# A change to a kernel

A Trainium2 kernel in Tile for eight cores. Each change is traced through the code before it is run; then its result is given, and at the end why.

## The inputs

From the reference program:

~~~python
kernel_name = 'mk_macaron_d1_jaxref_r8_404431'
~~~

The reference program's inputs, by name, type and shape, before any split over the cores:

~~~text
L0_attn_x: bfloat16 [1, 1024, 256]
L0_attn_W_c: bfloat16 [256, 64]
L0_attn_W_cp: bfloat16 [256, 192]
L0_attn_W_qc: bfloat16 [192, 2048]
L0_attn_W_qr: bfloat16 [192, 1024]
L0_attn_W_kc: bfloat16 [64, 2048]
L0_attn_W_kr: bfloat16 [256, 64]
L0_attn_W_v: bfloat16 [64, 2048]
L0_attn_W_o: bfloat16 [2048, 256]
L0_attn_W_idx: bfloat16 [256, 1024]
L0_attn_W_gate: bfloat16 [256, 8]
L0_attn_W_sq: bfloat16 [128, 128]
L0_attn_W_sk: bfloat16 [128, 128]
L0_attn_W_sv: bfloat16 [128, 128]
L0_attn_W_iout: bfloat16 [128, 256]
L0_ffn_gate_w: bfloat16 [8, 256]
L0_ffn_expert_w: bfloat16 [8, 256, 256]
L0_ffn_expert_b: bfloat16 [8, 256]
~~~

## The kernel

This version passes the check below.

~~~python
import numpy as np
import ml_dtypes
import concourse.bass as bass
from concourse import mybir
G = [list(range(8))]
F32, BF, FH = mybir.dt.float32, mybir.dt.bfloat16, mybir.dt.float16
A = mybir.AluOpType
AF = mybir.ActivationFunctionType
AX = mybir.AxisListType
SCALE = 1.0 / np.sqrt(192.0)
NEG = -1.0e30
def input_shard_spec():
    cols = (None, ("core_a", "core_b", "hbm"))
    return {
        "L0_attn_W_qc": cols,
        "L0_attn_W_qr": cols,
        "L0_attn_W_kc": cols,
        "L0_attn_W_v": cols,
        "L0_attn_W_o": (("core_a", "core_b", "hbm"), None),
        "L0_attn_W_idx": cols,
    }
def _as32(a):
    return np.ascontiguousarray(a).view(np.float32)
def _tables():
    inv = 1.0 / 10000.0 ** (np.arange(0, 64, 2).astype(np.float32) / 64)
    fr = np.outer(np.arange(1024, dtype=np.float32), inv)
    cos, sin = np.cos(fr).astype(np.float32), np.sin(fr).astype(np.float32)
    cc = np.concatenate([cos, cos], 1)
    ss = np.concatenate([-sin, sin], 1)
    tab = np.zeros((8, 128, 264), np.float32)
    sel = np.zeros((8, 8, 128), np.float32)
    for r in range(8):
        t = 8 * np.arange(128) + r
        kt = np.zeros((128, 256), np.float16)
        kt[64:, 0:128] = cc[t].T * SCALE
        kt[64:, 128:256] = ss[t].T * SCALE
        tab[r, :, 0:128] = _as32(kt)
        tab[r, :, 128:192] = _as32(np.concatenate([cc[t], ss[t]], 1).astype(np.float16))
        q = 8 * (np.arange(128) % 16) + r
        key = 8 * (np.arange(128) % 16) + np.arange(128) // 16
        mask = np.where(key[None, :] > q[:, None], NEG, 0.0).astype(ml_dtypes.bfloat16)
        tab[r, :, 192:256] = _as32(mask)
        tab[r, :, 256:264] = 128 * np.arange(8)[None, :] + np.arange(128)[:, None]
        sel[r, r, :] = 1.0
    st = np.zeros((128, 128), np.float32)
    st[:, 0:64] = _as32(np.eye(128).astype(ml_dtypes.bfloat16))
    st[:, 64:128] = _as32(np.eye(128).astype(np.float16))
    return tab, sel, st
def kernel(tc, ins, outs):
    nc = tc.nc
    x = ins["L0_attn_x"]
    out = outs[0]
    tab_np, sel_np, st_np = _tables()
    tab_d = nc.inline_tensor(tab_np, name="tabs")
    st_d = nc.inline_tensor(st_np, name="statics")
    sel_d = nc.inline_tensor(sel_np, name="sels")
    with (
        tc.sbuf_pool(name="sb", bufs=1) as sb,
        tc.sbuf_pool(name="wk", bufs=3) as wk,
        tc.psum_pool(name="ps", bufs=2) as ps,
        tc.manual_schedule(),
    ):
        def psS():
            return ps.tile([128, 1024], F32, name="psS", tag="S", bufs=2)
        def psT(dt=FH):
            return ps.tile([128, 512 if dt == F32 else 1024], dt, name="psT", tag="T", bufs=2)
        def psO(dt=F32):
            return ps.tile([128, 512 if dt == F32 else 1024], dt, name="psO", tag="O", bufs=1)
        def psX(dt=F32):
            return ps.tile([128, 512 if dt == F32 else 1024], dt, name="psX", tag="X", bufs=1)
        nc.scalar.preload_act_table_set("natural_log_exp_and_others")
        we = sb.tile([128, 16, 256], BF, name="we")
        wev = ins["L0_ffn_expert_w"].rearrange("e (h o) d -> o (e h) d", h=2)
        def load_we(eng, j):
            eng.dma_start(out=we[:, 4 * j:4 * j + 4, :], in_=wev[:, 4 * j:4 * j + 4, :])
        xb = sb.tile([128, 256], BF, name="xb")
        xv = x[0].rearrange("(k r) d -> k r d", r=8)
        eb = sb.tile([8, 256], BF, name="eb")
        gw = sb.tile([8, 256], BF, name="gw")
        st = sb.tile([128, 128], F32, name="st")
        load_we(nc.sync, 0)
        nc.scalar.dma_start(out=st[:], in_=st_d[:, :])
        load_we(nc.scalar, 1)
        nc.scalar.dma_start(out=gw[:], in_=ins["L0_ffn_gate_w"][:, :])
        nc.scalar.dma_start(out=eb[:], in_=ins["L0_ffn_expert_b"][:, :])
        pid = nc.sync.partition_id()
        mine = bass.ds(pid, 1)
        nc.sync.dma_start(out=xb[:], in_=xv[:, mine, :].rearrange("k a d -> k (a d)"))
        load_we(nc.sync, 2)
        load_we(nc.sync, 3)
        wqc = sb.tile([96, 2, 2, 128], BF, name="wqc")
        nc.scalar.dma_start(out=wqc[:], in_=ins["L0_attn_W_qc"].rearrange("(c p) (g n) -> p c g n", p=96, g=2))
        wkv = sb.tile([64, 2, 2, 128], BF, name="wkv")
        for j, n in enumerate(("L0_attn_W_kc", "L0_attn_W_v")):
            nc.sync.dma_start(out=wkv[:, j], in_=ins[n].rearrange("p (g n) -> p g n", g=2))
        wqr = sb.tile([96, 2, 2, 64], BF, name="wqr")
        nc.sync.dma_start(out=wqr[:], in_=ins["L0_attn_W_qr"].rearrange("(c p) (g n) -> p c g n", p=96, g=2))
        wo = sb.tile([128, 2, 256], BF, name="wo")
        nc.sync.dma_start(out=wo[:], in_=ins["L0_attn_W_o"].rearrange("(g p) n -> p g n", p=128))
        tab = sb.tile([128, 264], F32, name="tab")
        nc.sync.dma_start(out=tab[:], in_=tab_d[mine].rearrange("a p c -> (a p) c"))
        selm = sb.tile([8, 128], F32, name="selm")
        nc.sync.dma_start(out=selm[:], in_=sel_d[mine].rearrange("a p c -> (a p) c"))
        wz = sb.tile([128, 512], BF, name="wz")
        nc.vector.memset(wz[:], 0.0)
        idb = st[:, 0:64].bitcast(BF)
        idh = st[:, 64:128].bitcast(FH)
        idf = sb.tile([128, 128], F32, name="idf")
        nc.gpsimd.tensor_copy(idf[:], idb)
        wk_in = sb.tile([128, 2, 128], BF, name="wk_in")
        nc.gpsimd.dma_start(out=wk_in[:, :, 0:64], in_=ins["L0_attn_W_c"].rearrange("(c p) n -> p c n", p=128))
        nc.gpsimd.dma_start(out=wk_in[:, :, 64:128], in_=ins["L0_attn_W_kr"].rearrange("(c p) n -> p c n", p=128))
        wcp = sb.tile([128, 2, 192], BF, name="wcp")
        nc.gpsimd.dma_start(out=wcp[:], in_=ins["L0_attn_W_cp"].rearrange("(c p) n -> p c n", p=128))
        wgt = sb.tile([128, 2, 8], BF, name="wgt")
        nc.gpsimd.dma_start(out=wgt[:], in_=ins["L0_attn_W_gate"].rearrange("(c p) n -> p c n", p=128))
        wio = sb.tile([128, 128], BF, name="wio")
        widx = sb.tile([128, 2, 128], BF, name="widx")
        wsss = sb.tile([128, 3, 128], BF, name="wsss")
        def late_loads():
            nc.gpsimd.dma_start(out=wio[:], in_=ins["L0_attn_W_iout"][:, 0:128])
            nc.gpsimd.dma_start(out=widx[:], in_=ins["L0_attn_W_idx"].rearrange("(c p) n -> p c n", p=128))
            for j, n in enumerate(("L0_attn_W_sq", "L0_attn_W_sk", "L0_attn_W_sv")):
                nc.gpsimd.dma_start(out=wsss[:, j, :], in_=ins[n][:, :])
        late_loads()
        tokid = tab[:, 256:264]
        ktab = tab[64:128, 0:128].bitcast(FH)
        qtab = tab[:, 128:192].bitcast(FH)
        qcos, qsin = qtab[:, 0:64], qtab[:, 64:128]
        maskb = tab[:, 192:256].bitcast(BF)
        ones128 = sb.tile([128, 128], BF, name="ones128")
        nc.vector.memset(ones128[:], 1.0)
        onesh = sb.tile([8, 128], FH, name="onesh")
        nc.vector.memset(onesh[:], 1.0)
        epst = sb.tile([128, 1], F32, name="epst")
        nc.vector.memset(epst[:], 1e-5)
        V = sb.tile([128, 8, 65], FH, name="V")
        pw = psO()
        def fill(k, n=512):
            for _ in range(k):
                nc.tensor.matmul(pw[:, 0:n], lhsT=wz[:, 0:128], rhs=wz[:, 0:n], start=True, stop=True)
        fill(5)
        fill(1, 256)
        def ln_stats(src, n):
            stats = sb.tile([128, 6], F32, name=f"stats{n}")
            nc.vector.bn_stats(out=stats[:], in_=src)
            mv = sb.tile([128, 2], F32, name=f"mv{n}")
            nc.vector.bn_aggr(out=mv[:], in_=stats[:])
            rstd = sb.tile([128, 1], F32, name=f"rstd{n}")
            nc.scalar.activation(out=rstd[:], in_=mv[:, 1:2], func=AF.Ln, bias=epst[:])
            nc.scalar.activation(out=rstd[:], in_=rstd[:], func=AF.Exp, scale=-0.5)
            return mv, rstd
        def ln_apply(dst, src, mv, rstd):
            nc.vector.tensor_scalar(out=dst, in0=src, scalar1=mv[:, 0:1], scalar2=rstd[:],
                                    op0=A.subtract, op1=A.mult)
        def tr2(src, n, dt=FH):
            p = psT(dt)
            for c in range(2):
                nc.tensor.transpose(p[:, c * 128:(c + 1) * 128], src[:, c * 128:(c + 1) * 128],
                                    idh if dt == FH else idb)
            t = sb.tile([128, 2, 128], dt, name=f"tr{n}")
            nc.vector.tensor_copy(t[:].rearrange("p c t -> p (c t)"), p[:, 0:256])
            return t
        def gating(L, r, n):
            m8 = sb.tile([128, 8], F32, name=f"m8{n}")
            nc.vector.max(out=m8[:], in_=L)
            nm = sb.tile([128, 1], F32, name=f"nm{n}")
            nc.vector.tensor_scalar(out=nm[:], in0=m8[:, 0:1], scalar1=r, scalar2=-1.0, op0=A.mult, op1=A.mult)
            E = sb.tile([128, 8], F32, name=f"E{n}")
            nc.scalar.activation(out=E[:], in_=L, func=AF.Exp, bias=nm[:], scale=r)
            def rest():
                wm = sb.tile([128, 8], F32, name=f"wm{n}")
                den = sb.tile([128, 1], F32, name=f"den{n}")
                nc.vector.scalar_tensor_tensor(out=wm[:], in0=L, scalar=m8[:, 1:2], in1=E[:],
                                               op0=A.is_ge, op1=A.mult, accum_out=den[:])
                nc.vector.reciprocal(out=den[:], in_=den[:])
                w = sb.tile([128, 8], F32, name=f"w{n}")
                nc.vector.tensor_scalar(out=w[:], in0=wm[:], scalar1=den[:], scalar2=0.5, op0=A.mult, op1=A.mult)
                return w
            return rest
        class Moe:
            def __init__(self, n):
                self.n = n
                self.ys = [psS(), None]
                self.t = sb.tile([128, 8, 256], FH, name=f"moet{n}")
                self.acc = psO()
            def src(self, e):
                if self.ys[(e % 4) // 2] is None:
                    self.ys[1] = psS()
                o = 512 * (e % 2) + 256 * (e // 4)
                return self.ys[(e % 4) // 2][:, o:o + 256]
            def dense(self, es, xT):
                for e in es:
                    for c in range(2):
                        nc.tensor.matmul(self.src(e), lhsT=xT[:, c, :], rhs=weT[:, c, 256 * e:256 * e + 256],
                                         start=(c == 0), stop=(c == 1))
            def wh(self, w):
                self.whs = sb.tile([128, 8], FH, name=f"wh{self.n}")
                nc.vector.tensor_copy(self.whs[:], w[:])
            def whT(self):
                p = psX(FH)
                nc.tensor.transpose(p[0:8, 0:128], self.whs[:], idh)
                self.whTs = sb.tile([8, 128], FH, name=f"whT{self.n}")
                nc.vector.tensor_copy(self.whTs[:], p[0:8, 0:128])
            def bias(self, start):
                nc.tensor.matmul(self.acc[:, 0:256], lhsT=self.whTs[:], rhs=eb[:], start=start, stop=False)
            def evac(self, es, w):
                for e in es:
                    if e % 2 == 0:
                        nc.vector.tensor_scalar(out=self.t[:, e, :], in0=self.src(e), scalar1=w[:, e:e + 1],
                                                scalar2=None, op0=A.mult)
                    else:
                        nc.scalar.activation(out=self.t[:, e, :], in_=self.src(e), func=AF.Copy, scale=w[:, e:e + 1])
            def sum(self, es):
                for e in es:
                    nc.tensor.matmul(self.acc[:, 0:256], lhsT=idh, rhs=self.t[:, e, :], start=False, stop=(e == 7))
        weT = sb.tile([128, 2, 2048], BF, name="weT")
        def tr_we(j, ps2):
            for c in range(2):
                for b in range(4):
                    nc.tensor.transpose(ps2[c][:, b * 128:(b + 1) * 128], we[:, 4 * j + b, c * 128:(c + 1) * 128], idb)
        def cp_we(j, c, ps2):
            if c == 0:
                nc.vector.tensor_copy(weT[:, 0, j * 512:(j + 1) * 512], ps2[0][:, 0:512])
            else:
                nc.scalar.copy(out=weT[:, 1, j * 512:(j + 1) * 512], in_=ps2[1][:, 0:512])
        t0 = (psT(BF), psT(BF))
        tr_we(0, t0)
        cp_we(0, 0, t0)
        cp_we(0, 1, t0)
        gwp = psX(BF)
        for c in range(2):
            nc.tensor.transpose(gwp[:, c * 8:(c + 1) * 8], gw[:, c * 128:(c + 1) * 128], idb[0:8, 0:8])
        gwT = sb.tile([128, 2, 8], BF, name="gwT")
        nc.vector.tensor_copy(gwT[:].rearrange("p c t -> p (c t)"), gwp[:, 0:16])
        mv1, r1 = ln_stats(xb[:], "1")
        xT0 = sb.tile([128, 2, 128], BF, name="xT0")
        px = psO(BF)
        for c in range(2):
            nc.tensor.transpose(px[:, c * 128:(c + 1) * 128], xb[:, c * 128:(c + 1) * 128], idb)
        nc.vector.tensor_copy(xT0[:].rearrange("p c t -> p (c t)"), px[:, 0:256])
        lg = psX()
        for c in range(2):
            nc.tensor.matmul(lg[:, 0:8], lhsT=ones128[:], rhs=gwT[:, c, :], start=(c == 0), stop=(c == 1))
        scr = ps.tile([128, 2, 1024], BF, name="scr", tag="S", bufs=2)
        t1 = (scr[:, 0], scr[:, 1])
        tr_we(1, t1)
        for c in range(2):
            nc.tensor.matmul(lg[:, 8:16], lhsT=xT0[:, c, :], rhs=gwT[:, c, :], start=(c == 0), stop=(c == 1))
        lgs = sb.tile([128, 8], F32, name="lgs")
        nc.vector.tensor_copy(lgs[:], lg[:, 0:8])
        nmu = sb.tile([128, 1], F32, name="nmu")
        nc.vector.tensor_scalar(out=nmu[:], in0=mv1[:, 0:1], scalar1=-1.0, scalar2=None, op0=A.mult)
        L1 = sb.tile([128, 8], F32, name="L1")
        nc.vector.scalar_tensor_tensor(out=L1[:], in0=lgs[:], scalar=nmu[:], in1=lg[:, 8:16],
                                       op0=A.mult, op1=A.add)
        xh1 = sb.tile([128, 256], FH, name="xh1")
        ln_apply(xh1[:], xb[:], mv1, r1)
        cp_we(1, 1, t1)
        px = psO(FH)
        for c in range(2):
            nc.tensor.transpose(px[:, c * 128:(c + 1) * 128], xh1[:, c * 128:(c + 1) * 128], idh)
        gate1 = gating(L1[:], r1[:], "1")
        xT1 = sb.tile([128, 2, 128], FH, name="xT1")
        nc.vector.tensor_copy(xT1[:].rearrange("p c t -> p (c t)"), px[:, 0:256])
        cp_we(1, 0, t1)
        t2 = (psT(BF), psT(BF))
        tr_we(2, t2)
        m1 = Moe("1")
        m1.dense((0, 1), xT1)
        cp_we(2, 0, t2)
        cp_we(2, 1, t2)
        w1 = gate1()
        t3 = (psT(BF), psT(BF))
        tr_we(3, t3)
        m1.dense((2, 3), xT1)
        cp_we(3, 0, t3)
        cp_we(3, 1, t3)
        m1.evac((0, 1, 2, 3), w1)
        m1.wh(w1)
        QWm = sb.tile([96, 2, 2, 128], FH, name="QWm")
        for c in range(2):
            nc.gpsimd.tensor_copy(
                QWm[:, c, :, 64:128].rearrange("p h (two j) -> p h two j", two=2),
                wqr[:, c].rearrange("p h (j two) -> p h two j", two=2))
        p = psT(BF)
        for g in range(2):
            for c in range(2):
                nc.tensor.transpose(p[:, (g * 2 + c) * 96:(g * 2 + c + 1) * 96], wqc[:, c, g, :], idb[0:96, 0:96])
        for g in range(2):
            for j in range(2):
                nc.tensor.transpose(p[:, 384 + (g * 2 + j) * 64:384 + (g * 2 + j + 1) * 64], wkv[:, j, g, :],
                                    idb[0:64, 0:64])
        wT = sb.tile([128, 768], BF, name="wT")
        nc.vector.tensor_copy(wT[:, 0:640], p[:, 0:640])
        m1.dense((4, 5), xT1)
        nc.tensor.matmul(m1.acc[:, 0:256], lhsT=idb, rhs=xb[:], start=True, stop=False)
        m1.whT()
        m1.dense((6, 7), xT1)
        m1.sum((0, 1, 2, 3))
        m1.bias(False)
        pa = psX()
        for g in range(2):
            for c in range(2):
                nc.tensor.matmul(pa[0:96, (c * 2 + g) * 64:(c * 2 + g + 1) * 64],
                                 lhsT=wT[:, (g * 2 + c) * 96:(g * 2 + c + 1) * 96],
                                 rhs=wT[:, 384 + g * 128:384 + g * 128 + 64], start=True, stop=True)
        m1.evac((4, 5, 6, 7), w1)
        nc.scalar.copy(out=QWm[:, :, :, 0:64], in_=pa[0:96, 0:256].rearrange("p (c h n) -> p c h n", c=2, h=2))
        m1.sum((4, 5, 6, 7))
        x1p = m1.acc[:, 0:256]
        wkx = sb.tile([128, 2, 192], BF, name="wkx")
        nc.gpsimd.tensor_copy(wkx[:, :, 0:64], wk_in[:, :, 0:64])
        wkr = wk_in[:, :, 64:128].rearrange("p c (j two) -> p c two j", two=2)
        nc.gpsimd.tensor_copy(wkx[:, :, 64:128].rearrange("p c (two j) -> p c two j", two=2), wkr)
        for u in range(2):
            nc.gpsimd.tensor_copy(wkx[:, :, 128 + 32 * u:160 + 32 * u], wkr[:, :, 1 - u, :])
        wg32 = sb.tile([128, 2, 8], F32, name="wg32")
        nc.gpsimd.tensor_copy(wg32[:], wgt[:])
        nc.gpsimd.memset(V[:, :, 64:65], 1.0)
        QW = sb.tile([96, 8, 512], FH, name="QW")
        with tc.collective(replica_groups=G, shared_outs=[QW[:]], sems=1, stream="w") as cc:
            (recv,) = cc.sems
            inc = cc.remote_dma_broadcast_einops(QW[:], QWm[:].rearrange("p c h n -> p (c h n)"),
                                                 remote_sem=recv, repeat="R p f -> S p R f")
            cc.wait_inc(recv, inc, acquire=[QW[:]])
        mv2, r2 = ln_stats(x1p, "2")
        xh2 = sb.tile([128, 256], FH, name="xh2")
        ln_apply(xh2[:], x1p, mv2, r2)
        xT2 = tr2(xh2, "x2")
        x1 = sb.tile([128, 256], F32, name="x1")
        nc.scalar.copy(out=x1[:], in_=x1p)
        pk = psX()
        pkr = psT(F32)
        for c in range(2):
            nc.tensor.matmul(pkr[64:128, 0:128], lhsT=wkx[:, c, 64:128], rhs=xT2[:, c, :], start=(c == 0), stop=(c == 1))
        for c in range(2):
            nc.tensor.matmul(pkr[64:128, 128:256], lhsT=wkx[:, c, 128:192], rhs=xT2[:, c, :],
                             start=(c == 0), stop=(c == 1))
        for c in range(2):
            nc.tensor.matmul(pk[0:64, 0:128], lhsT=wkx[:, c, 0:64], rhs=xT2[:, c, :], start=(c == 0), stop=(c == 1))
        pc = psT(F32)
        cpT = sb.tile([96, 2, 128], FH, name="cpT")
        for m in range(2):
            for c in range(2):
                nc.tensor.matmul(pc[0:96, m * 128:(m + 1) * 128], lhsT=wcp[:, c, m * 96:(m + 1) * 96],
                                 rhs=xT2[:, c, :], start=(c == 0), stop=(c == 1))
        kT = sb.tile([128, 128], FH, name="kT")
        kt1 = sb.tile([128, 2, 128], F32, name="kt1")
        nc.scalar.activation(out=kT[0:64, :], in_=pk[0:64, 0:128], func=AF.Copy, scale=float(SCALE))
        nc.vector.tensor_tensor(out=kt1[64:128].rearrange("p a t -> p (a t)"), in0=pkr[64:128, 0:256], in1=ktab,
                                op=A.mult)
        nc.vector.tensor_tensor(out=kT[64:128, :], in0=kt1[64:128, 0, :], in1=kt1[64:128, 1, :], op=A.add)
        nc.scalar.copy(out=cpT[:].rearrange("p c t -> p (c t)"), in_=pc[0:96, 0:256])
        KA = sb.tile([128, 8, 128], FH, name="KA")
        with tc.collective(replica_groups=G, shared_outs=[KA[:]], sems=1, stream="k") as cc:
            (recv,) = cc.sems
            inc = cc.remote_dma_broadcast_einops(KA[:], kT[:], remote_sem=recv, repeat="R p f -> S p R f")
            cc.wait_inc(recv, inc, acquire=[KA[:]])
        xh32 = sb.tile([128, 256], F32, name="xh32")
        ln_apply(xh32[:], x1[:], mv2, r2)
        p = psX(F32)
        for c in range(2):
            nc.tensor.transpose(p[:, c * 128:(c + 1) * 128], xh32[:, c * 128:(c + 1) * 128], idf[:])
        xT32 = sb.tile([128, 2, 128], F32, name="xT32")
        nc.scalar.copy(out=xT32[:].rearrange("p c t -> p (c t)"), in_=p[:, 0:256])
        pg = psX()
        for c in range(2):
            nc.tensor.matmul(pg[0:8, 0:128], lhsT=wg32[:, c, :], rhs=xT32[:, c, :], start=(c == 0), stop=(c == 1))
        gT = sb.tile([8, 128], F32, name="gT")
        nc.scalar.copy(out=gT[:], in_=pg[0:8, 0:128])
        GA = sb.tile([8, 8, 128], F32, name="GA")
        XA = sb.tile([128, 8, 256], FH, name="XA")
        with tc.collective(replica_groups=G, shared_outs=[GA[:], XA[:]], sems=1, stream="x") as cc:
            (recv,) = cc.sems
            inc = cc.remote_dma_broadcast_einops(GA[:], gT[:], remote_sem=recv, repeat="R p f -> S p R f")
            inc += cc.remote_dma_broadcast_einops(XA[:], xh2[:], remote_sem=recv, repeat="R p f -> S p R f")
            cc.wait_inc(recv, inc, acquire=[GA[:], XA[:]])
        qT = sb.tile([128, 2, 8, 8, 16], FH, name="qT")
        QWv = QW[:].rearrange("p R (c g f) -> p c g R f", c=2, g=2)
        PQ = {}
        def q_mm(g):
            PQ[g] = pq = psS()
            for s in range(2):
                for c in range(2):
                    nc.tensor.matmul(pq[:, s * 512:(s + 1) * 512], lhsT=cpT[:, c, :], rhs=QWv[:, c, g, 4 * s:4 * s + 4, :],
                                     start=(c == 0), stop=(c == 1))
        def q_half(g, s):
            qtok = wk.tile([128, 4, 128], FH, name="qtok")
            nc.scalar.copy(out=qtok[:].rearrange("p h n -> p (h n)"), in_=PQ[g][:, s * 512:(s + 1) * 512])
            qv = qtok[:, :, 64:128]
            t1 = wk.tile([128, 4, 64], FH, name="qt1")
            t2 = wk.tile([128, 4, 64], FH, name="qt2")
            nc.vector.tensor_tensor(out=t1[:], in0=qv, in1=qcos.unsqueeze(1).to_broadcast([128, 4, 64]), op=A.mult)
            for u in range(2):
                nc.vector.tensor_tensor(
                    out=t2[:, :, 32 * u:32 * u + 32], in0=qv[:, :, 32 * (1 - u):32 * (1 - u) + 32],
                    in1=qsin[:, 32 * u:32 * u + 32].unsqueeze(1).to_broadcast([128, 4, 32]), op=A.mult)
            nc.vector.tensor_tensor(out=qv, in0=t1[:], in1=t2[:], op=A.add)
            pt = psT()
            for h in range(4):
                nc.tensor.transpose(pt[:, h * 128:(h + 1) * 128], qtok[:, h, :], idh)
            src = pt[:, 0:512].rearrange("p (h i q) -> p h i q", h=4, i=8)
            dst = qT[:, g, :, 4 * s:4 * s + 4, :].rearrange("p i h q -> p h i q")
            if s == 0:
                nc.vector.tensor_copy(dst, src)
            else:
                nc.scalar.copy(out=dst, in_=src)
        KR = sb.tile([64, 8, 8, 16], FH, name="KR")
        nc.gpsimd.tensor_copy(KR[:], KA[0:64].rearrange("p R (i k) -> p i R k", k=16))
        x1h = sb.tile([128, 2, 256], BF, name="x1h")
        nc.gpsimd.tensor_copy(x1h[:, 0, :], x1[:])
        nc.gpsimd.tensor_tensor(out=x1h[:, 1, :], in0=x1[:], in1=x1h[:, 0, :], op=A.subtract)
        def values():
            pv = psX(FH)
            for i in range(8):
                nc.tensor.transpose(pv[:, i * 64:(i + 1) * 64], KR[:, i].rearrange("p R k -> p (R k)"), idh[0:64, 0:64])
            nc.vector.tensor_copy(V[:, :, 0:64], pv[:, 0:512].rearrange("p (i d) -> p i d", i=8))
        Mm = sb.tile([128, 256], FH, name="Mm")
        Nr = sb.tile([128, 256], FH, name="Nr")
        MA = sb.tile([128, 8, 256], FH, name="MA")
        def out_weights():
            p = psX(BF)
            nc.tensor.transpose(p[:, 0:128], wio[:], idb)
            nc.scalar.copy(out=wT[:, 640:768], in_=p[:, 0:128])
            pm = psX()
            for g in range(2):
                nc.tensor.matmul(pm[64 * g:64 * g + 64, 0:256], lhsT=wT[:, 384 + g * 128 + 64:384 + g * 128 + 128],
                                 rhs=wo[:, g, :], start=True, stop=True)
            for g in range(2):
                nc.tensor.matmul(pm[:, 256:512], lhsT=wT[:, 640:768], rhs=wo[:, g, :], start=(g == 0), stop=(g == 1))
            nc.scalar.activation(out=Mm[:], in_=pm[:, 0:256], func=AF.Copy, scale=float(1.0 / SCALE))
            nc.scalar.copy(out=Nr[:], in_=pm[:, 256:512])
            with tc.collective(replica_groups=G, shared_outs=[MA[:]], sems=1, stream="m") as cc:
                (recv,) = cc.sems
                inc = cc.remote_dma_broadcast_einops(MA[:], Mm[:], remote_sem=recv, repeat="R p f -> S p R f")
                cc.wait_inc(recv, inc, acquire=[MA[:]])
        flat = GA[:].rearrange("p R k -> p (R k)")
        C = {}
        def idx0():
            C["t8"] = t8 = sb.tile([8, 8], F32, name="t8")
            nc.vector.max(out=t8[:], in_=flat)
        def idx1():
            ti = sb.tile([8, 8], mybir.dt.uint32, name="ti")
            nc.vector.max_index(out=ti[:], in_max=C["t8"][:], in_values=flat)
            tf = sb.tile([8, 8], F32, name="tf")
            nc.vector.tensor_copy(tf[:], ti[:])
            C["pi"] = pi = psX()
            nc.tensor.matmul(pi[:, 0:8], lhsT=selm[:], rhs=tf[:], start=True, stop=True)
        def idx2():
            tib = sb.tile([128, 8], F32, name="tib")
            nc.vector.tensor_copy(tib[:], C["pi"][:, 0:8])
            oh = sb.tile([128, 8, 8], FH, name="oh")
            nc.vector.tensor_tensor(out=oh[:], in0=tokid.unsqueeze(2).to_broadcast([128, 8, 8]),
                                    in1=tib[:].unsqueeze(1).to_broadcast([128, 8, 8]), op=A.is_equal)
            C["px"] = px = psX()
            for c in range(2):
                for R in range(8):
                    nc.tensor.matmul(px[:, c * 8:c * 8 + 8], lhsT=XA[:, R, c * 128:(c + 1) * 128], rhs=oh[:, R, :],
                                     start=(R == 0), stop=(R == 7))
        def idx3():
            xsT = sb.tile([128, 2, 8], FH, name="xsT")
            nc.vector.tensor_copy(xsT[:].rearrange("p c k -> p (c k)"), C["px"][:, 0:16])
            C["p2"] = p2 = psX()
            for c in range(2):
                nc.tensor.matmul(p2[:, 0:8], lhsT=widx[:, c, :], rhs=xsT[:, c, :], start=(c == 0), stop=(c == 1))
        def idx4():
            selT = sb.tile([128, 8], FH, name="selT")
            nc.vector.tensor_copy(selT[:], C["p2"][:, 0:8])
            C["p3"] = p3 = psX()
            for j in range(2):
                nc.tensor.matmul(p3[:, 8 * j:8 * j + 8], lhsT=wsss[:, j, :], rhs=selT[:], start=True, stop=True)
            nc.tensor.matmul(p3[0:8, 128:256], lhsT=selT[:], rhs=wsss[:, 2, :], start=True, stop=True)
        def idx5():
            sqk = sb.tile([128, 16], FH, name="sqk")
            nc.vector.tensor_copy(sqk[:], C["p3"][:, 0:16])
            C["sv"] = sv = sb.tile([8, 128], FH, name="sv")
            nc.vector.tensor_copy(sv[:], C["p3"][0:8, 128:256])
            C["p4"] = p4 = psX()
            nc.tensor.matmul(p4[0:8, 0:8], lhsT=sqk[:, 0:8], rhs=sqk[:, 8:16], start=True, stop=True)
        def idx6():
            isd = float(1.0 / np.sqrt(128.0))
            smx = sb.tile([8, 1], F32, name="smx")
            nc.vector.tensor_reduce(out=smx[:], in_=C["p4"][0:8, 0:8], axis=AX.X, op=A.max, negate=True)
            nc.vector.tensor_scalar(out=smx[:], in0=smx[:], scalar1=isd, scalar2=None, op0=A.mult)
            C["sP"] = sP = sb.tile([8, 8], FH, name="sP")
            C["sl"] = sl = sb.tile([8, 1], F32, name="sl")
            nc.scalar.activation(out=sP[:], in_=C["p4"][0:8, 0:8], func=AF.Exp, bias=smx[:], scale=isd,
                                 accum_out=sl[:])
        def idx7():
            sl = C["sl"]
            nc.vector.reciprocal(out=sl[:], in_=sl[:])
            slb = sb.tile([8, 1], FH, name="slb")
            nc.vector.tensor_scalar(out=slb[:], in0=sl[:], scalar1=0.125, scalar2=None, op0=A.mult)
            C["p5"] = p5 = psX()
            nc.tensor.matmul(p5[0:8, 0:1], lhsT=C["sP"][:], rhs=slb[:], start=True, stop=True)
        def idx8():
            su = sb.tile([8, 1], FH, name="su")
            nc.vector.tensor_copy(su[:], C["p5"][0:8, 0:1])
            C["p6"] = p6 = psX()
            nc.tensor.matmul(p6[:, 0:1], lhsT=C["sv"][:], rhs=su[:], start=True, stop=True)
        def idx9():
            sbT = sb.tile([128, 1], FH, name="sbT")
            nc.vector.tensor_copy(sbT[:], C["p6"][:, 0:1])
            C["p7"] = p7 = psX()
            nc.tensor.matmul(p7[0:1, 0:256], lhsT=sbT[:], rhs=Nr[:], start=True, stop=True)
        CA = sb.tile([8, 256], FH, name="CA")
        def idx10():
            cR = sb.tile([1, 256], FH, name="cR")
            nc.vector.tensor_copy(cR[:], C["p7"][0:1, 0:256])
            with tc.collective(replica_groups=G, shared_outs=[CA[:]], sems=1, stream="c") as cc:
                (recv,) = cc.sems
                inc = cc.remote_dma_broadcast_einops(CA[:], cR[:], remote_sem=recv, repeat="R p f -> S (R p) f")
                cc.wait_inc(recv, inc, acquire=[CA[:]])
        idx_steps = [idx0, idx1, idx2, idx3, idx4, idx5, idx6, idx7, idx8, idx9, idx10]
        KAv = KA[:].rearrange("p R (i k) -> p i R k", k=16)
        OT = sb.tile([128, 8, 8, 16], FH, name="OT")
        PO = psO()
        units = [(7, (0,)), (6, (0,)), (7, (1,)), (6, (1,)), (5, (0,)), (5, (1,)), (4, (0,)), (4, (1,)),
                 (3, (0, 1)), (2, (0, 1)), (1, (0, 1)), (0, (0, 1))]
        S, P, NM, PTP, PTS = {}, {}, {}, {}, {}
        def st_qk(u):
            i, gs = units[u]
            S[u] = s = psS()
            nb = (i + 4) // 4
            for g in gs:
                o = 512 * g if len(gs) == 2 else 0
                lq = qT[:, g, i].rearrange("p h q -> p (h q)")
                for b in range(nb):
                    hi = min(4 * b + 4, i + 1)
                    nc.tensor.matmul(s[:, o + 512 * b:o + 128 * hi], lhsT=lq, rhs=KAv[:, 4 * b:hi],
                                     start=True, stop=(b != nb - 1))
                nc.tensor.matmul(s[:, o + 128 * i:o + 128 * i + 128], lhsT=idb, rhs=maskb, start=False, stop=True)
        def st_max(u):
            i, gs = units[u]
            nk = 128 * (i + 1)
            NM[u] = nm = wk.tile([128, 2], F32, name="nmx")
            if len(gs) == 2:
                nc.vector.tensor_reduce(out=nm[:], in_=S[u][:].rearrange("p (g k) -> p g k", g=2)[:, :, 0:nk],
                                        axis=AX.X, op=A.max, negate=True)
            else:
                nc.vector.tensor_reduce(out=nm[:, 0:1], in_=S[u][:, 0:nk], axis=AX.X, op=A.max, negate=True)
        def st_exp(u):
            i, gs = units[u]
            nk = 128 * (i + 1)
            P[u] = pp = wk.tile([128, 1024], FH, name="P")
            for n, g in enumerate(gs):
                o = 512 * n
                nc.scalar.activation(out=pp[:, o:o + nk], in_=S[u][:, o:o + nk], func=AF.Exp, bias=NM[u][:, n:n + 1])
        def st_tr(u):
            i, gs = units[u]
            nk = 128 * (i + 1)
            PTP[u] = pt = psT()
            for n in range(len(gs)):
                for j in range(i + 1):
                    nc.tensor.transpose(pt[:, n * nk + j * 128:n * nk + (j + 1) * 128],
                                        P[u][:, 512 * n + j * 128:512 * n + (j + 1) * 128], idh)
        def st_pt(u):
            i, gs = units[u]
            w = 128 * (i + 1) * len(gs)
            PTS[u] = PT = wk.tile([128, 1024], FH, name="PT")
            if u in (9, 11):
                nc.vector.tensor_copy(PT[:, 0:w], PTP[u][:, 0:w])
            else:
                nc.scalar.copy(out=PT[:, 0:w], in_=PTP[u][:, 0:w])
        def st_pv(u):
            i, gs = units[u]
            nk = 128 * (i + 1)
            po = PO[:, 256 * (i % 2):256 * (i % 2) + 256]
            for n, g in enumerate(gs):
                for j in range(i + 1):
                    nc.tensor.matmul(po[:, 128 * g:128 * g + 65], lhsT=PTS[u][:, n * nk + j * 128:n * nk + (j + 1) * 128],
                                     rhs=V[:, j, :], start=(j == 0), stop=(j == i))
        OS = {}
        def norm(u):
            i, gs = units[u]
            if gs[-1] == 0:
                return
            pov = PO[:, 256 * (i % 2):256 * (i % 2) + 256].rearrange("p (g d) -> p g d", g=2)
            rl = wk.tile([128, 2], F32, name="rl")
            nc.vector.reciprocal(out=rl[:], in_=pov[:, :, 64])
            OS[u] = osb = wk.tile([128, 2, 64], FH, name="osb")
            nc.vector.tensor_tensor(out=osb[:], in0=pov[:, :, 0:64],
                                    in1=rl[:].unsqueeze(2).to_broadcast([128, 2, 64]), op=A.mult)
        def norm2(u):
            i, gs = units[u]
            if u not in OS:
                return
            pot = psT()
            nc.tensor.transpose(pot[:, 0:128], OS[u][:].rearrange("p g d -> p (g d)"), idh)
            nc.scalar.copy(out=OT[:, :, i, :], in_=pot[:, 0:128].rearrange("p (h q) -> p h q", h=8))
        def idx(k=1):
            for _ in range(k):
                if idx_steps:
                    idx_steps.pop(0)()
        n = len(units)
        out_weights()
        q_mm(0)
        q_half(0, 0)
        q_half(0, 1)
        q_mm(1)
        st_qk(0)
        q_half(1, 0)
        st_max(0)
        q_half(1, 1)
        st_qk(1)
        st_exp(0)
        st_max(1)
        for u in range(n):
            if u + 1 < n:
                st_exp(u + 1)
            if u + 2 < n:
                st_qk(u + 2)
            st_tr(u)
            if u == 0:
                values()
            if u >= 2:
                norm(u - 2)
                idx()
            if u + 2 < n:
                st_max(u + 2)
            st_pt(u)
            if u >= 1:
                st_pv(u - 1)
            if u >= 2:
                norm2(u - 2)
            if u >= 4:
                idx()
        st_pv(n - 1)
        norm(n - 2)
        norm2(n - 2)
        norm(n - 1)
        norm2(n - 1)
        idx(20)
        pout = psX()
        for k in range(2):
            nc.tensor.matmul(pout[:, 0:256], lhsT=idb, rhs=x1h[:, k, :], start=(k == 0), stop=False)
        nc.tensor.matmul(pout[:, 0:256], lhsT=onesh[:], rhs=CA[:], start=False, stop=False)
        for R in range(8):
            nc.tensor.matmul(pout[:, 0:256], lhsT=OT[:, R].rearrange("p i q -> p (i q)"), rhs=MA[:, R, :],
                             start=False, stop=(R == 7))
        x2p = pout[:, 0:256]
        mv3, r3 = ln_stats(x2p, "3")
        xh3 = sb.tile([128, 256], FH, name="xh3")
        ln_apply(xh3[:], x2p, mv3, r3)
        xT3 = tr2(xh3, "x3")
        x2 = sb.tile([128, 256], F32, name="x2")
        nc.scalar.copy(out=x2[:], in_=x2p)
        lg2 = psT(F32)
        for c in range(2):
            nc.tensor.matmul(lg2[:, 0:8], lhsT=xT3[:, c, :], rhs=gwT[:, c, :], start=(c == 0), stop=(c == 1))
        L2 = sb.tile([128, 8], F32, name="L2")
        nc.vector.tensor_copy(L2[:], lg2[:, 0:8])
        gate2 = gating(L2[:], 1.0, "2")
        m2 = Moe("2")
        m2.dense((0, 1, 2, 3), xT3)
        w2 = gate2()
        m2.wh(w2)
        m2.evac((0, 1), w2)
        m2.whT()
        m2.evac((2, 3), w2)
        m2.dense((4, 5), xT3)
        m2.bias(True)
        m2.sum((0, 1))
        m2.dense((6, 7), xT3)
        m2.sum((2, 3))
        m2.evac((4, 5, 6, 7), w2)
        m2.sum((4, 5, 6, 7))
        yo = sb.tile([128, 256], BF, name="yo")
        nc.vector.tensor_tensor(out=yo[:], in0=m2.acc[:, 0:256], in1=x2[:], op=A.add)
        ov = out[0].rearrange("(k r) d -> k r d", r=8)
        YA = sb.tile([128, 8, 256], BF, name="YA")
        for h in range(2):
            sl = slice(64 * h, 64 * h + 64)
            with tc.collective(replica_groups=G, shared_outs=[YA[sl]], sems=1, stream=f"y{h}") as cc:
                (recv,) = cc.sems
                inc = cc.remote_dma_broadcast_einops(YA[sl], yo[sl], remote_sem=recv, repeat="R p f -> S p R f")
                cc.wait_inc(recv, inc, acquire=[YA[sl]])
        for h in range(2):
            sl = slice(64 * h, 64 * h + 64)
            (nc.sync, nc.scalar)[h].dma_start(out=ov[sl], in_=YA[sl])
~~~

## The check

Each version is built for the chip and then run in the instruction-level simulator with its race detector on. The run must end, and the outputs must be finite and agree with the reference within bounds. A version can fail by a data race, a semaphore race, a deadlock, NaN or inf, wrong values, a read of memory that it has not written, or a refusal by the build. The simulator fills memory that was never written with NaN and refuses most reads of bytes that still belong to an earlier tile. Tile gives a tile its slot at its first write; tiles of one tag take their slots in the order in which the code first writes them, while other ready work may be reordered; a deadlock over slots is found when the kernel is built.

## Change 1, to the kernel above

~~~diff
--- before.py
+++ after.py
@@ -136,9 +136,10 @@
         nc.vector.memset(epst[:], 1e-5)
         V = sb.tile([128, 8, 65], FH, name="V")
         pw = psO()
-        def fill(k, n=512):
+        def fill(k, n=512, to=None):
+            to = pw[:, 0:n] if to is None else to
             for _ in range(k):
-                nc.tensor.matmul(pw[:, 0:n], lhsT=wz[:, 0:128], rhs=wz[:, 0:n], start=True, stop=True)
+                nc.tensor.matmul(to, lhsT=wz[:, 0:128], rhs=wz[:, 0:to.shape[-1]], start=True, stop=True)
         fill(5)
         fill(1, 256)
         def ln_stats(src, n):
@@ -153,6 +154,8 @@
         def ln_apply(dst, src, mv, rstd):
             nc.vector.tensor_scalar(out=dst, in0=src, scalar1=mv[:, 0:1], scalar2=rstd[:],
                                     op0=A.subtract, op1=A.mult)
+        def ps_fill():
+            return psS()[:, 0:512]
         def tr2(src, n, dt=FH):
             p = psT(dt)
             for c in range(2):
@@ -293,22 +296,40 @@
                                     idb[0:64, 0:64])
         wT = sb.tile([128, 768], BF, name="wT")
         nc.vector.tensor_copy(wT[:, 0:640], p[:, 0:640])
+        spare = m1.acc[:, 256:512]
+        fill(3, to=spare)
         m1.dense((4, 5), xT1)
         nc.tensor.matmul(m1.acc[:, 0:256], lhsT=idb, rhs=xb[:], start=True, stop=False)
-        m1.whT()
-        m1.dense((6, 7), xT1)
-        m1.sum((0, 1, 2, 3))
-        m1.bias(False)
         pa = psX()
         for g in range(2):
             for c in range(2):
                 nc.tensor.matmul(pa[0:96, (c * 2 + g) * 64:(c * 2 + g + 1) * 64],
                                  lhsT=wT[:, (g * 2 + c) * 96:(g * 2 + c + 1) * 96],
                                  rhs=wT[:, 384 + g * 128:384 + g * 128 + 64], start=True, stop=True)
-        m1.evac((4, 5, 6, 7), w1)
+        m1.dense((6, 7), xT1)
+        m1.evac((4,), w1)
+        m1.evac((5,), w1)
         nc.scalar.copy(out=QWm[:, :, :, 0:64], in_=pa[0:96, 0:256].rearrange("p (c h n) -> p c h n", c=2, h=2))
-        m1.sum((4, 5, 6, 7))
+        m1.evac((6, 7), w1)
+        m1.sum((0, 1, 2, 3))
+        m1.whT()
+        p = psT(BF)
+        nc.tensor.transpose(p[:, 0:128], wio[:], idb)
+        m1.sum((4, 5))
+        m1.bias(False)
+        m1.sum((6, 7))
         x1p = m1.acc[:, 0:256]
+        Mm = sb.tile([128, 256], FH, name="Mm")
+        Nr = sb.tile([128, 256], FH, name="Nr")
+        MA = sb.tile([128, 8, 256], FH, name="MA")
+        nc.scalar.copy(out=wT[:, 640:768], in_=p[:, 0:128])
+        pm = psX()
+        pn = psT(F32)
+        for g in range(2):
+            nc.tensor.matmul(pm[64 * g:64 * g + 64, 0:256], lhsT=wT[:, 384 + g * 128 + 64:384 + g * 128 + 128],
+                             rhs=wo[:, g, :], start=True, stop=True)
+        for g in range(2):
+            nc.tensor.matmul(pn[:, 0:256], lhsT=wT[:, 640:768], rhs=wo[:, g, :], start=(g == 0), stop=(g == 1))
         wkx = sb.tile([128, 2, 192], BF, name="wkx")
         nc.gpsimd.tensor_copy(wkx[:, :, 0:64], wk_in[:, :, 0:64])
         wkr = wk_in[:, :, 64:128].rearrange("p c (j two) -> p c two j", two=2)
@@ -324,12 +345,17 @@
             inc = cc.remote_dma_broadcast_einops(QW[:], QWm[:].rearrange("p c h n -> p (c h n)"),
                                                  remote_sem=recv, repeat="R p f -> S p R f")
             cc.wait_inc(recv, inc, acquire=[QW[:]])
+        fill(4, to=ps_fill())
         mv2, r2 = ln_stats(x1p, "2")
+        nc.scalar.activation(out=Mm[:], in_=pm[:, 0:256], func=AF.Copy, scale=float(1.0 / SCALE))
+        with tc.collective(replica_groups=G, shared_outs=[MA[:]], sems=1, stream="m") as cc:
+            (recv,) = cc.sems
+            inc = cc.remote_dma_broadcast_einops(MA[:], Mm[:], remote_sem=recv, repeat="R p f -> S p R f")
+            cc.wait_inc(recv, inc, acquire=[MA[:]])
         xh2 = sb.tile([128, 256], FH, name="xh2")
         ln_apply(xh2[:], x1p, mv2, r2)
         xT2 = tr2(xh2, "x2")
-        x1 = sb.tile([128, 256], F32, name="x1")
-        nc.scalar.copy(out=x1[:], in_=x1p)
+        nc.scalar.copy(out=Nr[:], in_=pn[:, 0:256])
         pk = psX()
         pkr = psT(F32)
         for c in range(2):
@@ -357,38 +383,45 @@
             (recv,) = cc.sems
             inc = cc.remote_dma_broadcast_einops(KA[:], kT[:], remote_sem=recv, repeat="R p f -> S p R f")
             cc.wait_inc(recv, inc, acquire=[KA[:]])
+        x1 = sb.tile([128, 256], F32, name="x1")
         xh32 = sb.tile([128, 256], F32, name="xh32")
-        ln_apply(xh32[:], x1[:], mv2, r2)
-        p = psX(F32)
-        for c in range(2):
-            nc.tensor.transpose(p[:, c * 128:(c + 1) * 128], xh32[:, c * 128:(c + 1) * 128], idf[:])
         xT32 = sb.tile([128, 2, 128], F32, name="xT32")
-        nc.scalar.copy(out=xT32[:].rearrange("p c t -> p (c t)"), in_=p[:, 0:256])
-        pg = psX()
-        for c in range(2):
-            nc.tensor.matmul(pg[0:8, 0:128], lhsT=wg32[:, c, :], rhs=xT32[:, c, :], start=(c == 0), stop=(c == 1))
         gT = sb.tile([8, 128], F32, name="gT")
-        nc.scalar.copy(out=gT[:], in_=pg[0:8, 0:128])
         GA = sb.tile([8, 8, 128], F32, name="GA")
         XA = sb.tile([128, 8, 256], FH, name="XA")
-        with tc.collective(replica_groups=G, shared_outs=[GA[:], XA[:]], sems=1, stream="x") as cc:
-            (recv,) = cc.sems
-            inc = cc.remote_dma_broadcast_einops(GA[:], gT[:], remote_sem=recv, repeat="R p f -> S p R f")
-            inc += cc.remote_dma_broadcast_einops(XA[:], xh2[:], remote_sem=recv, repeat="R p f -> S p R f")
-            cc.wait_inc(recv, inc, acquire=[GA[:], XA[:]])
+        gp = {}
+        def gates1():
+            gp[0] = p = psX(F32)
+            for c in range(2):
+                nc.tensor.transpose(p[:, c * 128:(c + 1) * 128], xh32[:, c * 128:(c + 1) * 128], idf[:])
+        def gates2():
+            nc.scalar.copy(out=xT32[:].rearrange("p c t -> p (c t)"), in_=gp[0][:, 0:256])
+        def gates3():
+            gp[1] = pg = psX()
+            for c in range(2):
+                nc.tensor.matmul(pg[0:8, 0:128], lhsT=wg32[:, c, :], rhs=xT32[:, c, :], start=(c == 0), stop=(c == 1))
+        def gates4():
+            nc.scalar.copy(out=gT[:], in_=gp[1][0:8, 0:128])
+            with tc.collective(replica_groups=G, shared_outs=[GA[:], XA[:]], sems=1, stream="x") as cc:
+                (recv,) = cc.sems
+                inc = cc.remote_dma_broadcast_einops(GA[:], gT[:], remote_sem=recv, repeat="R p f -> S p R f")
+                inc += cc.remote_dma_broadcast_einops(XA[:], xh2[:], remote_sem=recv, repeat="R p f -> S p R f")
+                cc.wait_inc(recv, inc, acquire=[GA[:], XA[:]])
         qT = sb.tile([128, 2, 8, 8, 16], FH, name="qT")
         QWv = QW[:].rearrange("p R (c g f) -> p c g R f", c=2, g=2)
         PQ = {}
-        def q_mm(g):
-            PQ[g] = pq = psS()
-            for s in range(2):
-                for c in range(2):
-                    nc.tensor.matmul(pq[:, s * 512:(s + 1) * 512], lhsT=cpT[:, c, :], rhs=QWv[:, c, g, 4 * s:4 * s + 4, :],
-                                     start=(c == 0), stop=(c == 1))
-        def q_half(g, s):
-            qtok = wk.tile([128, 4, 128], FH, name="qtok")
+        QT = {}
+        def q_mm(g, s):
+            if s == 0:
+                PQ[g] = psS()
+            for c in range(2):
+                nc.tensor.matmul(PQ[g][:, s * 512:(s + 1) * 512], lhsT=cpT[:, c, :], rhs=QWv[:, c, g, 4 * s:4 * s + 4, :],
+                                 start=(c == 0), stop=(c == 1))
+        def q_evac(g, s):
+            QT[g, s] = qtok = wk.tile([128, 4, 128], FH, name="qtok", bufs=4)
             nc.scalar.copy(out=qtok[:].rearrange("p h n -> p (h n)"), in_=PQ[g][:, s * 512:(s + 1) * 512])
-            qv = qtok[:, :, 64:128]
+        def q_rope(g, s):
+            qv = QT[g, s][:, :, 64:128]
             t1 = wk.tile([128, 4, 64], FH, name="qt1")
             t2 = wk.tile([128, 4, 64], FH, name="qt2")
             nc.vector.tensor_tensor(out=t1[:], in0=qv, in1=qcos.unsqueeze(1).to_broadcast([128, 4, 64]), op=A.mult)
@@ -397,12 +430,14 @@
                     out=t2[:, :, 32 * u:32 * u + 32], in0=qv[:, :, 32 * (1 - u):32 * (1 - u) + 32],
                     in1=qsin[:, 32 * u:32 * u + 32].unsqueeze(1).to_broadcast([128, 4, 32]), op=A.mult)
             nc.vector.tensor_tensor(out=qv, in0=t1[:], in1=t2[:], op=A.add)
-            pt = psT()
+        def q_tr(g, s):
+            QT[g, s, "p"] = pt = psT()
             for h in range(4):
-                nc.tensor.transpose(pt[:, h * 128:(h + 1) * 128], qtok[:, h, :], idh)
-            src = pt[:, 0:512].rearrange("p (h i q) -> p h i q", h=4, i=8)
+                nc.tensor.transpose(pt[:, h * 128:(h + 1) * 128], QT[g, s][:, h, :], idh)
+        def q_cp(g, s, eng):
+            src = QT[g, s, "p"][:, 0:512].rearrange("p (h i q) -> p h i q", h=4, i=8)
             dst = qT[:, g, :, 4 * s:4 * s + 4, :].rearrange("p i h q -> p h i q")
-            if s == 0:
+            if eng == "v":
                 nc.vector.tensor_copy(dst, src)
             else:
                 nc.scalar.copy(out=dst, in_=src)
@@ -416,25 +451,6 @@
             for i in range(8):
                 nc.tensor.transpose(pv[:, i * 64:(i + 1) * 64], KR[:, i].rearrange("p R k -> p (R k)"), idh[0:64, 0:64])
             nc.vector.tensor_copy(V[:, :, 0:64], pv[:, 0:512].rearrange("p (i d) -> p i d", i=8))
-        Mm = sb.tile([128, 256], FH, name="Mm")
-        Nr = sb.tile([128, 256], FH, name="Nr")
-        MA = sb.tile([128, 8, 256], FH, name="MA")
-        def out_weights():
-            p = psX(BF)
-            nc.tensor.transpose(p[:, 0:128], wio[:], idb)
-            nc.scalar.copy(out=wT[:, 640:768], in_=p[:, 0:128])
-            pm = psX()
-            for g in range(2):
-                nc.tensor.matmul(pm[64 * g:64 * g + 64, 0:256], lhsT=wT[:, 384 + g * 128 + 64:384 + g * 128 + 128],
-                                 rhs=wo[:, g, :], start=True, stop=True)
-            for g in range(2):
-                nc.tensor.matmul(pm[:, 256:512], lhsT=wT[:, 640:768], rhs=wo[:, g, :], start=(g == 0), stop=(g == 1))
-            nc.scalar.activation(out=Mm[:], in_=pm[:, 0:256], func=AF.Copy, scale=float(1.0 / SCALE))
-            nc.scalar.copy(out=Nr[:], in_=pm[:, 256:512])
-            with tc.collective(replica_groups=G, shared_outs=[MA[:]], sems=1, stream="m") as cc:
-                (recv,) = cc.sems
-                inc = cc.remote_dma_broadcast_einops(MA[:], Mm[:], remote_sem=recv, repeat="R p f -> S p R f")
-                cc.wait_inc(recv, inc, acquire=[MA[:]])
         flat = GA[:].rearrange("p R k -> p (R k)")
         C = {}
         def idx0():
@@ -559,7 +575,7 @@
             i, gs = units[u]
             w = 128 * (i + 1) * len(gs)
             PTS[u] = PT = wk.tile([128, 1024], FH, name="PT")
-            if u in (9, 11):
+            if u in (3, 5, 7, 9, 11):
                 nc.vector.tensor_copy(PT[:, 0:w], PTP[u][:, 0:w])
             else:
                 nc.scalar.copy(out=PT[:, 0:w], in_=PTP[u][:, 0:w])
@@ -589,22 +605,43 @@
             pot = psT()
             nc.tensor.transpose(pot[:, 0:128], OS[u][:].rearrange("p g d -> p (g d)"), idh)
             nc.scalar.copy(out=OT[:, :, i, :], in_=pot[:, 0:128].rearrange("p (h q) -> p h q", h=8))
-        def idx(k=1):
-            for _ in range(k):
-                if idx_steps:
-                    idx_steps.pop(0)()
+        def idx(ks):
+            for k in ks:
+                idx_steps[k]()
+        SCHED = {(1, 0): (0,), (2, 0): (1,), (3, 0): (2,), (3, 1): (3,), (4, 0): (4,), (4, 1): (5,), (5, 0): (6,),
+                 (6, 1): (7,), (7, 0): (8,), (7, 1): (9,), (8, 0): (10,)}
         n = len(units)
-        out_weights()
-        q_mm(0)
-        q_half(0, 0)
-        q_half(0, 1)
-        q_mm(1)
+        q_mm(0, 0)
+        q_evac(0, 0)
+        ln_apply(xh32[:], x1p, mv2, r2)
+        gates1()
+        q_mm(0, 1)
+        q_rope(0, 0)
+        q_evac(0, 1)
+        q_tr(0, 0)
+        gates2()
+        q_mm(1, 0)
+        q_cp(0, 0, "v")
+        q_evac(1, 0)
+        q_rope(0, 1)
+        gates3()
+        q_mm(1, 1)
+        q_tr(0, 1)
+        q_cp(0, 1, "s")
+        q_evac(1, 1)
+        q_rope(1, 0)
+        gates4()
         st_qk(0)
-        q_half(1, 0)
+        q_tr(1, 0)
         st_max(0)
-        q_half(1, 1)
+        q_cp(1, 0, "s")
+        q_rope(1, 1)
         st_qk(1)
+        q_tr(1, 1)
+        values()
+        nc.scalar.copy(out=x1[:], in_=x1p)
         st_exp(0)
+        q_cp(1, 1, "s")
         st_max(1)
         for u in range(n):
             if u + 1 < n:
@@ -612,11 +649,9 @@
             if u + 2 < n:
                 st_qk(u + 2)
             st_tr(u)
-            if u == 0:
-                values()
             if u >= 2:
                 norm(u - 2)
-                idx()
+            idx(SCHED.get((u, 0), ()))
             if u + 2 < n:
                 st_max(u + 2)
             st_pt(u)
@@ -624,14 +659,12 @@
                 st_pv(u - 1)
             if u >= 2:
                 norm2(u - 2)
-            if u >= 4:
-                idx()
+            idx(SCHED.get((u, 1), ()))
         st_pv(n - 1)
         norm(n - 2)
         norm2(n - 2)
         norm(n - 1)
         norm2(n - 1)
-        idx(20)
         pout = psX()
         for k in range(2):
             nc.tensor.matmul(pout[:, 0:256], lhsT=idb, rhs=x1h[:, k, :], start=(k == 0), stop=False)
@@ -670,12 +703,11 @@
         nc.vector.tensor_tensor(out=yo[:], in0=m2.acc[:, 0:256], in1=x2[:], op=A.add)
         ov = out[0].rearrange("(k r) d -> k r d", r=8)
         YA = sb.tile([128, 8, 256], BF, name="YA")
-        for h in range(2):
-            sl = slice(64 * h, 64 * h + 64)
-            with tc.collective(replica_groups=G, shared_outs=[YA[sl]], sems=1, stream=f"y{h}") as cc:
-                (recv,) = cc.sems
-                inc = cc.remote_dma_broadcast_einops(YA[sl], yo[sl], remote_sem=recv, repeat="R p f -> S p R f")
-                cc.wait_inc(recv, inc, acquire=[YA[sl]])
-        for h in range(2):
-            sl = slice(64 * h, 64 * h + 64)
-            (nc.sync, nc.scalar)[h].dma_start(out=ov[sl], in_=YA[sl])
+        halves = [slice(0, 64), slice(64, 128)]
+        with tc.collective(replica_groups=G, shared_outs=[YA[h] for h in halves], sems=2, stream="y") as cc:
+            incs = [cc.remote_dma_broadcast_einops(YA[h], yo[h], remote_sem=sem, repeat="R p f -> S p R f")
+                    for h, sem in zip(halves, cc.sems)]
+            for h, sem, inc in zip(halves, cc.sems, incs):
+                cc.wait_inc(sem, inc, acquire=[YA[h]])
+        for h, eng in zip(halves, (nc.sync, nc.scalar)):
+            eng.dma_start(out=ov[h], in_=YA[h])
~~~

### Trace

1. Hunks in order.
 - `fill` gains `to`, a PSUM destination, with `rhs` width `to.shape[-1]`.
 - `ps_fill` returns columns 0:512 of a new tag S tile.
 - MoE 1: `fill(3, to=spare)` goes into `m1.acc[:, 256:512]` (tag O); `pa` moves ahead of `whT` (tag X); evac, sum and bias are reordered; a tag T tile transposes `wio`; `pm` (X) and `pn` (T) are computed early.
 - `fill(4, to=ps_fill())`; the `Mm` evacuation and stream "m" move ahead of `xh2`; `Nr` is copied from `pn`; the copy into `x1` is removed here.
 - `x1` is declared after stream "k"; the gate path becomes `gates1` to `gates4`.
 - `q_mm` and `q_half` are split; `qtok` gets `bufs=4`.
 - `out_weights` is deleted.
 - `st_pt` puts units 3, 5 and 7 on VectorE as well.
 - `idx` is driven by `SCHED`; the prologue is interleaved and holds the `x1` copy and `values()`.
 - The output becomes one stream "y" with two semaphores.

2. `fill` widths. With `to=spare`, `to.shape[-1]` is 256, so `rhs=wz[:, 0:256]`; with `ps_fill()` it is 512, one bank of fp32. The default calls give `pw[:, 0:512]` and `pw[:, 0:256]` as before. `wz` was memset. Legal.

3. Tag O, bufs 1. Does the fill disturb the accumulation in `m1.acc`? The fill uses `start=True`, and the Trainium skill's PSUM page says that this clears the written bits of the whole bank. It is issued before `nc.tensor.matmul(m1.acc[:, 0:256], lhsT=idb, rhs=xb[:], start=True, stop=False)`, so no group is open. Afterwards come sums 0–3, sums 4–5, bias, and sums 6–7 with `stop=(e == 7)`; none of these restarts. The slot is freed by `px`, whose last read is the `xT1` copy, earlier in the code. `x1p` now lives until the late `x1` copy, while `PO` is first written in `st_pv(0)` at u=1, later. Closed.

4. Tag X, bufs 1. The writes run `pa`, `whT`, `pm`, `pk`, gates `p`, `pg`, `pv`, then idx tiles.
 - `pa` is read by the `QWm` copy before `whT`.
 - `whTs` is copied before `pm`.
 - `Mm` reads `pm` before `pk` is written, and the `kT` activation reads `pk` before `gates1`.
 - `gates2` precedes `gates3`, and `gates4` precedes `values()`.
 - `SCHED` puts idx1 at u=2, idx2 at 3, through idx10 at 8; each reads its predecessor before taking a new tile. All eleven steps occur.
 Closed.

5. Tag T, bufs 2. The `wT` tile, the `wio` tile, `pn`, tr2's tile, `pkr` and `pc` follow each other.
 - `pn` takes the slot of the `wT` tile, already copied.
 - tr2's tile takes that of the `wio` tile, copied into `wT[:, 640:768]`.
 - `pkr` needs a slot free, and `nc.scalar.copy(out=Nr[:], in_=pn[:, 0:256])`, which frees that of `pn`, stands before it.
 - `q_tr(1, 0)` follows `q_cp(0, 0, "v")`; `q_tr(1, 1)` follows `q_cp(0, 1, "s")`; `st_tr(1)` follows `q_cp(1, 1, "s")`.
 No cycle.

6. Tag S, bufs 2. `ps_fill` takes the slot of `ys[0]` after evac 4 and 5; `PQ[0]` takes that of `ys[1]` after evac 6 and 7; `PQ[1]` takes the filler's. `st_qk(0)` comes after `q_evac(0, 1)`, and `st_qk(1)` after `q_evac(1, 1)`. Middle trip u=5: `st_qk(7)` needs S[5], whose `st_exp(5)` was emitted at u=4. Closed.

7. Data of moved reads. `Mm` reads `pm`, whose operands `wT[:, 448:512]`, `wT[:, 576:640]` and `wo` are written earlier. `pn` reads `wT[:, 640:768]` after its copy. `xh32` is now computed from `x1p` directly, with `ln_apply(xh32[:], x1p, mv2, r2)` in the prologue; `gates1` follows it. `idx0` at u=1 reads `GA`, acquired in `gates4`. `qtok` has four tiles and four buffers.

8. `x1` moved, so who reads it, and where? In the new text `x1 = sb.tile([128, 256], F32, name="x1")` is a declaration only. The sole write is `nc.scalar.copy(out=x1[:], in_=x1p)`, in the prologue after `values()`. The readers of `x1` are the two lines
 `nc.gpsimd.tensor_copy(x1h[:, 0, :], x1[:])`
 `nc.gpsimd.tensor_tensor(out=x1h[:, 1, :], in0=x1[:], in1=x1h[:, 0, :], op=A.subtract)`.
 Are they inside a function called later? They stand at kernel level, after `KR` and before `def values()`.

9. Were those lines moved by the diff? One hunk covers old lines 397 to 408 and the next begins at old line 416. The seven lines between are the two of `KR`, the three of `x1h`, `def values():` and `pv = psX(FH)`. They are unchanged, so they are traced before `q_mm(0, 0)` and hence well before the `x1` copy.

10. Can the framework reorder the read behind the write? Dependencies are tracked from the access history, so a read traced before any write of the tile has no producer to wait on; the later copy becomes at most a write after that read. `x1` gets its slot only at its first write, so at the read it has neither slot nor contents. Before the change the copy stood right after `xT2 = tr2(xh2, "x2")`, ahead of these reads. This is a read of an unwritten tile on every schedule, whether flagged when traced or met as NaN-filled bytes. Had it run on, `x1h` would enter `pout` through `lhsT=idb`.

11. Remaining places. Stream "y" pairs each half with its own semaphore and one wait each. `YA[h]` halves are disjoint on partitions 0–63 and 64–127. The `st_pt` change reads PSUM and writes SBUF fp16 on VectorE, which is legal. The internals of the collective are not printed, so no fault is placed there.

12. Weighing: slots, banks and groups close. The one certain fault is step 8: `x1h` is formed from `x1` before anything writes `x1`, independent of timing. The forecast is a failure as a read of never-written memory; NaN downstream or a refusal when traced are lesser alternatives for the same lines.

Verdict before the run: it reads memory that it has not written, or goes out of bounds (chance of passing: 3 in 100).

### Result

The version read memory that it had not written, or went out of bounds.

~~~text
concourse.bass_interp.WorkerFailure: Worker process crashed during simulation: 1 (exit code 1), 2 (exit code 1), 4 (exit code 1), 5 (exit code 1), 6 (exit code 1)
Worker 1 raised RuntimeError: Attempt to read data for sbuf tensor x1_407 (id: 66) accessed memory that's uninitialized
(The other workers' errors are in this exception's `raised`, and on stderr.)
~~~

## Trying a fix

Steps 8 to 10 found this fault. The message's uninitialized sbuf tensor `x1_407` is `x1`, read by the two `x1h` lines before its sole write. Both reads have to follow that copy in the prologue; the copy itself keeps its intended late place.

~~~diff
--- before.py
+++ after.py
@@ -445,6 +445,4 @@
         nc.gpsimd.tensor_copy(KR[:], KA[0:64].rearrange("p R (i k) -> p i R k", k=16))
         x1h = sb.tile([128, 2, 256], BF, name="x1h")
-        nc.gpsimd.tensor_copy(x1h[:, 0, :], x1[:])
-        nc.gpsimd.tensor_tensor(out=x1h[:, 1, :], in0=x1[:], in1=x1h[:, 0, :], op=A.subtract)
         def values():
             pv = psX(FH)
@@ -641,4 +639,6 @@
         values()
         nc.scalar.copy(out=x1[:], in_=x1p)
+        nc.gpsimd.tensor_copy(x1h[:, 0, :], x1[:])
+        nc.gpsimd.tensor_tensor(out=x1h[:, 1, :], in0=x1[:], in1=x1h[:, 0, :], op=A.subtract)
         st_exp(0)
         q_cp(1, 1, "s")
~~~

Both Pool reads now have the ScalarE copy as their producer, and `pout` reads `x1h` far later. No tile or PSUM slot is added. Pool now reaches these lines after the sends of stream "x" and before those of stream "c", and the copy waits on nothing that Pool does later, so no cycle arises. The remaining risk is a fault in the new collective "y" or the early "m" stream that the crash hid; a pass is likely. Chance of passing: 88 in 100.

The patched version passed the check.

The pass confirms that both `x1h` reads are in order once they follow the copy, and that the rest of change 1, stream "y" and the early stream "m" included, holds in the check; the patched version was not run on a chip. The patch cures the fault and gives up no part of the change: the late copy stays. The printed code shows no second place to mend.

## Why change 1 failed

The deciding rule is that a read traced before its tile's write gets no wait for that write. It comes from the code's order and Tile's access history. Before the change, the copy right after `xT2 = tr2(xh2, "x2")` stood ahead of the two `x1h` lines that read `x1`. The change moved it behind them.

A chip would be harmed too, though this was not run: `x1h` is the residual added into `pout`, and it would be formed from whatever SBUF held.

The trace in hindsight. The forecast was right, and by the real cause. The deciding steps 8, 9 and 10 hold. The hunk headers give old lines 397 to 408 and 416 on, which leaves the seven lines that step 9 lists.

Step 10 leaves open a refusal when traced or a meeting with NaN-filled bytes. The run showed neither exactly: the build went through, and the simulator stopped with an error at the read itself. Step 10 also says that `x1` has no slot at the read. The message shows a built read of an SBUF tensor, so the read had an address, and only the contents were missing.

The patched version keeps the slot order of steps 3 to 6, and its pass agrees with those closures.

To carry over. When a change moves a write of a tile to a later place in the code, look for every reader of that tile between the old and new places, unchanged lines and kernel-level statements among function definitions included.
